# Re-spreading of layer 1 and layer 2 matmuls over the chunk slots of a PE step, with the DVE's rounding remainders reordered

A Trainium2 kernel in raw Bass, reviewed for correctness before it was run.

## The reference

~~~python
import numpy as np
import jax
import jax.numpy as jnp
def _softmax(x, axis=-1):
    return jax.nn.softmax(x, axis=axis)
def _gelu(x):
    return jax.nn.gelu(x, approximate=True)
def _silu(x):
    return jax.nn.silu(x)
def _sigmoid(x):
    return jax.nn.sigmoid(x)
def _layernorm(x, axis=-1, eps=1e-05):
    m = jnp.mean(x, axis=axis, keepdims=True)
    v = jnp.var(x, axis=axis, keepdims=True)
    return (x - m) / jnp.sqrt(v + eps)
def _scatter_add(tgt, idx, src, axis=0):
    return tgt.at[idx].add(src)
def _segment_sum(src, seg, n):
    return jax.ops.segment_sum(src, seg, n)
kernel_name = 'mk_gnn_preln_d1_gnn_r8_a14c38'
def setup_inputs(seed: int=0):
    np.random.seed(seed)
    _w = jnp.asarray
    def _rec_inputs():
        import jax
        import jax.numpy as jnp
        _gk = jax.random.key(seed)
        x = -0.000202 + 1 * jax.random.normal(jax.random.fold_in(_gk, 1), (6250, 128), jnp.float32)
        _s = jax.random.randint(jax.random.fold_in(_gk, 2), (50000,), 0, 6250, jnp.int32)
        _d = jax.random.randint(jax.random.fold_in(_gk, 3), (50000,), 0, 6250, jnp.int32)
        _loop = jnp.arange(6250, dtype=jnp.int32)
        src = jnp.concatenate([_s, _d, _loop])
        dst = jnp.concatenate([_d, _s, _loop])
        _o = jnp.argsort(dst, stable=True)
        src = src[_o]
        dst = dst[_o]
        edge_attr_128 = -8.16379e-05 + 0.999858 * jax.random.normal(jax.random.fold_in(_gk, 12), (106250, 128), jnp.float32)
        return (x, src, dst, edge_attr_128)
    x, src, dst, edge_attr_128 = _rec_inputs()
    def _L0_gnn_setup():
        import jax, jax.numpy as jnp
        import numpy as np
        N_NODES = 6250
        N_EDGES = 100000
        F_X = 128
        F_E = 128
        HIDDEN = 512
        F_OUT = 128
        key = jax.random.key(seed)
        k1, k2, k3, k4, k5, k6 = jax.random.split(key, 6)
        nodes = jax.random.normal(k1, (N_NODES, F_X), dtype=jnp.float32)
        edge_attr = jax.random.normal(k2, (N_EDGES, F_E), dtype=jnp.float32)
        senders = jax.random.randint(k3, (N_EDGES,), 0, N_NODES, dtype=jnp.int32)
        receivers = jax.random.randint(k4, (N_EDGES,), 0, N_NODES, dtype=jnp.int32)
        W1 = jax.random.normal(k5, (F_E + F_X, HIDDEN), dtype=jnp.float32) * (1.0 / np.sqrt(F_E + F_X))
        b1 = jnp.zeros((HIDDEN,), dtype=jnp.float32)
        W2 = jax.random.normal(k6, (HIDDEN, F_OUT), dtype=jnp.float32) * (1.0 / np.sqrt(HIDDEN))
        b2 = jnp.zeros((F_OUT,), dtype=jnp.float32)
        return {'nodes': nodes, 'edge_attr': edge_attr, 'senders': senders, 'receivers': receivers, 'W1': W1, 'b1': b1, 'W2': W2, 'b2': b2}
    _L0_gnn_all = _L0_gnn_setup()
    _L0_gnn_in = {k: v for k, v in _L0_gnn_all.items() if k in ('W1', 'b1', 'W2', 'b2')}
    del _L0_gnn_all
    return {'x': x, 'src': src, 'dst': dst, 'edge_attr_128': edge_attr_128, 'L0_gnn_W1': _L0_gnn_in['W1'], 'L0_gnn_b1': _L0_gnn_in['b1'], 'L0_gnn_W2': _L0_gnn_in['W2'], 'L0_gnn_b2': _L0_gnn_in['b2']}
def reference(x, src, dst, edge_attr_128, L0_gnn_W1, L0_gnn_b1, L0_gnn_W2, L0_gnn_b2):
    import jax
    import jax.numpy as jnp
    def _L0_gnn_ref(nodes, edge_attr, senders, receivers, W1, b1, W2, b2):
        import jax, jax.numpy as jnp
        import numpy as np
        N_NODES = 6250
        N_EDGES = 100000
        F_X = 128
        F_E = 128
        HIDDEN = 512
        F_OUT = 128
        agg = jax.ops.segment_sum(edge_attr, receivers, num_segments=N_NODES)
        x = jnp.concatenate([agg, nodes], axis=1)
        h = jax.nn.relu(x @ W1 + b1)
        return h @ W2 + b2
    h = jnp.maximum(_layernorm(x, axis=-1), 0.0)
    x = x + _L0_gnn_ref(h, edge_attr_128, src, dst, L0_gnn_W1, L0_gnn_b1, L0_gnn_W2, L0_gnn_b2)
    return x
_drawn_inputs = setup_inputs
def setup_inputs(seed=0):
    import zlib
    import numpy as np
    out = dict(_drawn_inputs(seed))
    spreads = {'L0_gnn_b1': (0.0, 0.1), 'L0_gnn_b2': (0.0, 0.1)}
    factors = {}
    for name, (base, spread) in spreads.items():
        noise = np.random.default_rng([zlib.crc32(name.encode()), seed]).standard_normal(out[name].shape)
        drawn = base * np.exp(spread * noise) if base else spread * noise
        out[name] = jnp.asarray(drawn.astype(out[name].dtype))
    for name, factor in factors.items():
        out[name] = (out[name] * factor).astype(out[name].dtype)
    return out
~~~

## The kernel before

This version passed the check below.

Parts that the change does not touch are left out, as marked.

~~~python
from contextlib import ExitStack
import concourse.bass as bass
from concourse import mybir
P = 128
F32 = mybir.dt.float32
F32R = mybir.dt.float32r
BF16 = mybir.dt.bfloat16
I32 = mybir.dt.int32
ALU = mybir.AluOpType
ACT = mybir.ActivationFunctionType
AX_X = mybir.AxisListType.X
G = 5
CHUNK = P * G
W = 48
SC = 7
BLOCK = 2 * P
LEAD = 6
WIDE = 512
PARTS = [(0, 2), (2, 2), (4, 3)]
BANK = [0, 1, 2, 3, 0, 1, 2, 3, 0, 1, 2, 0, 1, 2]
PLAIN = [0, 3, 2]
HALVED = [1, 2, 4, 5, 6]
POOLED = 6
APART = [[1, 2, 4, 5], [1, 4, 5]]
SINCE = [next(d for d in range(1, 15) if BANK[(i - d) % 14] == BANK[i]) for i in range(14)]
def graph_layer(nc, x, dst, edge_attr, W1, b1, W2, b2, out):
    N, F = x.shape
    E = edge_attr.shape[0]
    H = W1.shape[1]
    HT = H // P
    FULL = E // CHUNK
    REST = E - FULL * CHUNK
    KREST = REST // G
    NCH = FULL + 1
    NB = -(-N // BLOCK)
    NLAST = N - (NB - 1) * BLOCK
    STEPS = NB - 1
    CA, CB = P, NCH - P
    NWIDE = -(-N // WIDE)
    assert F == P and H == HT * P and HT == 4
    assert REST == KREST * G and 0 < KREST <= P and CHUNK % REST == 0
    assert STEPS % 2 == 0 and (STEPS - 1) * SC < NCH <= STEPS * SC and NLAST % 2 == 0
    HALF_AGG = NWIDE // 2 * WIDE
    LASTC = NCH - (STEPS - 1) * SC
    assert LASTC == 6
    def width(b):
        return NLAST // 2 if isinstance(b, int) and b == NB - 1 else P
    with ExitStack() as ctx:
        def sb(name, shape, dt=F32):
            return ctx.enter_context(nc.sbuf_tensor(name, shape, dt))
        def sem(name):
            return ctx.enter_context(nc.semaphore(name))
        edges = sb("edges", [P, 2 * SC, G * F])
        aggT = sb("aggT", [P, NWIDE * WIDE])
        hT_hi = sb("hT_hi", [P, NB * BLOCK], F32R)
# ... lines 56 to 58 left out
        relB = sb("relB", [CB, CHUNK])
        relT = sb("relT", [P, STEPS * SC, G])
        relT_h = sb("relT_h", [P, STEPS * SC, G], BF16)
        colA = sb("colA", [P, 6])
        colB = sb("colB", [CB, 6])
# ... lines 64 to 79 left out
        agg_lo = sb("agg_lo", [P, 2, BLOCK], F32R)
        w2 = sb("w2", [P, HT, F])
        b1_row = sb("b1_row", [HT, P])
        b1_col = sb("b1_col", [P, HT])
        b2_all = sb("b2_all", [P, F])
        negmean = sb("negmean", [P, 2, 2])
# ... lines 86 to 91 left out
        xn = sb("xn", [P, 2, 2, F])
        hidden = [sb(f"hidden{i}", [P, HT, BLOCK]) for i in range(2)]
        outrow = sb("outrow", [P, 2, 2 * F])
        early = [h[:, :, :].rearrange("p t n -> p (t n)").bitcast(I32) for h in hidden]
# ... lines 96 to 101 left out
        bank = [ctx.enter_context(nc.psum_tensor(f"bank{i}", [P, 512], F32)) for i in range(8)]
# ... lines 103 to 142 left out
        hT_hi_ready = sem("hT_hi_ready")
        hT_lo_ready = sem("hT_lo_ready")
        hidden_summed = sem("hidden_summed")
        hidden_ready = sem("hidden_ready")
        out_summed = sem("out_summed")
        out_copied = sem("out_copied")
        out_added = sem("out_added")
# ... lines 150 to 166 left out
        def landed(eng, s, par, q, k):
            for i, (k0, n) in enumerate(PARTS):
                if k == k0:
                    eng.wait_ge(edges_landed[par * len(PARTS) + i], 16 * (q + 1))
            if isinstance(s, int) and s == STEPS - 1 and k == LASTC - 1:
                eng.wait_ge(edges_landed[par * len(PARTS) + 2], 16 * (q + 2))
        def is_last(s):
            return isinstance(s, int) and s == STEPS - 1
        def plain(par, k):
            return k != POOLED and k not in APART[par]
        def apart_before(par, q, k):
            return q * (len(APART[0]) + len(APART[1])) + par * len(APART[0]) + APART[par].index(k)
# ... lines 179 to 190 left out
        def _(sp):
# ... lines 192 to 197 left out
            def load(s, par, i, refill=True):
                k0, n = PARTS[i]
                if refill:
                    sp.wait_ge(chunk_summed, (s - 2) * SC + k0 + n)
                sp.dma_start(edges[:, par * SC + k0:par * SC + k0 + n, :],
                             chunks_v[:, bass.ds(s * SC + k0, n), :]
                             ).then_inc(edges_landed[par * len(PARTS) + i], 16)
            def load_x(b, par, q):
                if not isinstance(q, int) or q > 0:
                    sp.wait_ge(x_landed[par], 16 * q)
                sp.dma_start(xs[:, bass.ds(b, 1), :], x_v[:, bass.ds(b, 1), :]).then_inc(x_landed[par], 16)
            def store(n, par, b=None):
                b = n if b is None else b
                sp.wait_ge(out_added, n + 1)
                w = width(b)
                if w == P:
                    sp.dma_start(out_v[:, bass.ds(b, 1), :], outrow[:, par:par + 1, :]).then_inc(stored[par], 16)
                else:
                    sp.dma_start(out_last_v, outrow[0:w, par, :]).then_inc(stored[par], 16)
            for s in range(2):
# ... lines 218 to 238 left out
            load(s, 1, 1)
            sp.wait_ge(chunk_summed, (s - 2) * SC + 6)
            sp.dma_start(edges[:, SC + 4, :], chunks_v[:, FULL - 1, :]).then_inc(edges_landed[5], 16)
            sp.wait_ge(edges_landed[5], 16 * 12)
            sp.dma_start(edges[0:KREST, SC + 5, :], rest_v).then_inc(edges_landed[5], 16)
            for b in range(s - 4, NB):
                store(b, b % 2)
# ... lines 246 to 262 left out
        def _(pool):
# ... lines 264 to 291 left out
            def finish(n, par, b, again=False):
                w = width(b)
                pool.wait_ge(out_copied, n + 1)
                pool.wait_ge(residual_ready, NB if again else b + 1)
                row = outrow[0:w, par, :]
                nc.gpsimd.tensor_tensor(row, row, xs[0:w, bass.ds(b, 1), :].rearrange("p b f -> p (b f)"),
                                        ALU.add).then_inc(out_added, 1)
            def step(s, par, q):
                landed(pool, s, par, q, 4)
                if not isinstance(s, int) or s > 0:
                    pool.wait_ge(chunk_summed, s * SC)
                take_apart(nc.gpsimd, pool, POOLED, par * SC + POOLED, s, pool_rem_ready, pool_low_ready)
                layernorm(s + 1, 1 - par)
                add_b2(s + 1)
                if not isinstance(s, int) or s >= 2:
                    finish(s - 2, par, s - 2)
            layernorm(0, 0)
# ... lines 309 to 333 left out
        def _(act):
# ... lines 335 to 341 left out
            act.dma_start(w2[:, :, :], W2.rearrange("(t p) f -> p t f", p=P)).then_inc(weights_landed, 16)
            act.dma_start(xs[0:NLAST // 2, NB - 1, :], x_last_v).then_inc(x_last_landed, 16)
            def row_of_x(b, j):
                return xs[0:width(b), bass.ds(b, 1), j * F:(j + 1) * F].rearrange("p b f -> p (b f)")
            def means(b, par):
                w = width(b)
                for j in range(2):
                    ins = nc.scalar.activation(xn[0:w, par, j, :], row_of_x(b, j), ACT.Copy, scale=-1.0 / F,
                                               accum_out=negmean[0:w, par, j:j + 1])
                ins.then_inc(means_ready, 1)
            def sum_squares(b, par):
                w = width(b)
                for j in range(2):
                    ins = nc.scalar.activation(xn[0:w, par, j, :], row_of_x(b, j), ACT.Square,
                                               bias=negmean[0:w, par, j:j + 1], accum_out=squares[0:w, par, j:j + 1])
                ins.then_inc(squares_ready, 1)
            def normalise(b, par):
                w = width(b)
                for j in range(2):
                    ins = nc.scalar.activation(
                        xn[0:w, par, j, :], xs[0:w, bass.ds(b, 1), j * F:(j + 1) * F].rearrange("p b f -> p (b f)"),
                        ACT.Relu, bias=shift[0:w, par, j:j + 1], scale=rstd[0:w, par, j:j + 1])
                ins.then_inc(xn_ready, 1)
            def h_out(b):
                w = width(b)
                act.wait_ge(h_turned, b + 1)
                nc.scalar.activation(hT_hi[:, bass.ds(b * BLOCK, 2 * w)], tr_ps[:, 0:2 * w],
                                     ACT.Copy).then_inc(hT_hi_ready, 1)
            def copy_out(n, par, b, q):
                w = width(b)
                act.wait_ge(out_summed, n + 1)
                if not isinstance(q, int) or q > 0:
                    act.wait_ge(stored[par], 16 * q)
                nc.scalar.activation(outrow[0:w, par, :], out_ps[0:w, 0:2 * F], ACT.Copy).then_inc(out_copied, 1)
            def round_agg(n, par, b, added):
                w = width(b)
                act.wait_ge(agg_added, added)
                if not isinstance(n, int) or n >= 2:
                    act.wait_ge(hidden_summed, 2 * n - 2)
                nc.scalar.activation(agg_hi[:, par, 0:2 * w].rearrange("f (j p) -> f j p", j=2),
                                     aggT[:, bass.ds(b * BLOCK, 2 * w)].rearrange("f (p j) -> f j p", j=2),
                                     ACT.Copy).then_inc(agg_hi_ready, 1)
            def relu(n, par, b, first=False):
                w = width(b)
                for t in range(HT):
                    if t % 2 == 0:
                        act.wait_ge(hidden_summed, 2 * n + t // 2 + 1)
                    if t == 0 and not first:
                        act.wait_ge(out_summed, n - 1)
                    nc.scalar.activation(hidden[par][:, t, 0:2 * w],
                                         hid_ps[t // 2][:, (t % 2) * 2 * w:(t % 2 + 1) * 2 * w], ACT.Relu,
                                         bias=b1_col[:, t:t + 1]).then_inc(hidden_ready, 1)
            def step(s, par, q):
                if is_last(s):
                    act.wait_ge(x_last_landed, 16)
                elif not isinstance(s, int) or s >= 2:
                    act.wait_ge(x_landed[1 - par], 16 * q)
                h_out(s)
                means(s + 1, 1 - par)
                act.wait_ge(means_ready, s + 2)
                if not isinstance(s, int) or s > 0:
                    round_agg(s - 1, 1 - par, s - 1, s * SC + 2)
                sum_squares(s + 1, 1 - par)
                act.wait_ge(rstd_ready, s + 2)
                if not isinstance(s, int) or s >= 2:
                    copy_out(s - 2, par, s - 2, q - 1)
                normalise(s + 1, 1 - par)
                if is_last(s):
                    round_agg(s, par, s, NCH)
                if not isinstance(s, int) or s > 0:
                    relu(s - 1, 1 - par, s - 1, first=isinstance(s, int) and s < 3)
            act.wait_ge(iota_ready, 2)
            act.wait_ge(x_first_landed, 16)
            means(0, 0)
            act.wait_ge(means_ready, 1)
            sum_squares(0, 0)
            act.wait_ge(rstd_ready, 1)
            normalise(0, 0)
            act.wait_ge(weights_landed, 64)
            nc.scalar.activation(w1_hi[:, :, :], w1[:, :, :], ACT.Copy).then_inc(w1_hi_ready, 1)
            step(0, 0, 0)
            act.wait_ge(columns_turned, 2)
            nc.scalar.activation(b1_col[:, :], hid_ps[0][:, 0:HT], ACT.Copy).then_inc(hidden_ready, HT)
            act.wait_ge(hidden_ready, HT)
            for s in (1, 2):
                step(s, s % 2, s // 2)
            with act.Fori(1, (STEPS - 2) // 2) as m:
                step(2 * m + 1, 1, m)
                step(2 * m + 2, 0, m + 1)
            step(STEPS - 1, 1, (STEPS - 1) // 2)
            h_out(NB - 1)
            copy_out(NB - 3, 0, NB - 3, (NB - 3) // 2)
            round_agg(NB - 1, 0, NB - 1, NCH)
            for b in (NB - 2, NB - 1):
                relu(b, b % 2, b)
            for b in (NB - 2, NB - 1):
                copy_out(b, b % 2, b, b // 2)
            act.wait_ge(flag_ready, 1)
            again = act.value_load(flag[0:1, 0:1], min_val=0, max_val=1)
            with act.If(again > 0):
                act.wait_ge(wide_added, NCH * NWIDE + 1)
                def again_block(n, par, b, q):
                    round_agg(n, par, b, NCH)
                    relu(n, par, b)
                    copy_out(n, par, b, q)
                with act.Fori(0, (NB - 1) // 2) as i:
                    again_block(NB + 2 * i, 1, 2 * i, i + NB // 2)
                    again_block(NB + 2 * i + 1, 0, 2 * i + 1, i + NB // 2 + 1)
                again_block(2 * NB - 1, 1, NB - 1, NB - 1)
        @block.vector
        def _(dve):
            links = [0]
            def link(ins):
                links[0] += 1
                ins.then_inc(vec_step, 1)
                dve.wait_ge(vec_step, links[0])
            def build(c, par, k):
                if not plain(par, k):
                    nc.vector.tensor_tensor(
                        onehot_h[:, HALVED.index(k), :, :], at(relT_h, c).to_broadcast([P, W, G]), iota_h[:, :, :],
                        ALU.is_equal).then_inc(onehot_ready, 1)
                    return
                hot = onehot[:, PLAIN.index(k), :, :]
                nc.vector.tensor_tensor(
                    hot, at(relT, c).rearrange("p c g -> p (c g)").unsqueeze(2).to_broadcast([P, G, W]),
                    iota[:, 0:W].unsqueeze(1).to_broadcast([P, G, W]), ALU.is_equal).then_inc(onehot_ready, 1)
            def rest_of_h(b):
                w = width(b)
                dve.wait_ge(hT_hi_ready, b + 1)
                cols = bass.ds(b * BLOCK, 2 * w)
                nc.vector.tensor_tensor(hT_lo[:, cols], tr_ps[:, 0:2 * w], hT_hi[:, cols].bitcast(F32),
                                        ALU.subtract).then_inc(hT_lo_ready, 1)
            def rest_of_agg(n, par, b):
                w = width(b)
                dve.wait_ge(agg_hi_ready, n + 1)
                split = lambda t: t.rearrange("f (j p) -> f j p", j=2)
                nc.vector.tensor_tensor(split(agg_lo[:, par, 0:2 * w]),
                                        aggT[:, bass.ds(b * BLOCK, 2 * w)].rearrange("f (p j) -> f j p", j=2),
                                        split(agg_hi[:, par, 0:2 * w].bitcast(F32)), ALU.subtract).then_inc(agg_lo_ready, 1)
            def prepare(c, s, par, q, k):
                if plain(par, k) or k == POOLED:
                    build(c, par, k)
                    return
                landed(dve, s, par, q, [k0 for k0, _ in PARTS if k0 <= k][-1])
                landed(dve, s, par, q, k)
                take_apart(nc.vector, dve, k, par * SC + k, apart_before(par, q, k), rem_ready, low_ready,
                           between=lambda: build(c, par, k))
            def add_chunk(c, base, slot, first=False):
                dve.wait_ge(chunk_summed, c + 1)
                if not first:
                    dve.wait_ge(agg_added, c)
                win = aggT[:, bass.ds(base, W)]
                nc.vector.tensor_tensor(win, chunk_ps[BANK[slot]][:, 0:W], win, ALU.add).then_inc(agg_added, 1)
            def step(s, par, q):
                last = is_last(s)
                _, bases = nc.values_load_multi_w_load_instructions(
                    base_tab[0:1, bass.ds(s, 1), :].rearrange("a s k -> a (s k)"), engines=[dve.engine], min_val=0,
                    max_val=N - 1, skip_runtime_bounds_check_because="clamped when written")
                for k in range(LASTC if last else SC):
                    c = s * SC + k
                    if k + LEAD < SC and (not last or k + LEAD < LASTC):
                        prepare(c + LEAD, s, par, q, k + LEAD)
                    elif not last and not (is_last(s + 1) and k + LEAD - SC >= LASTC):
                        prepare(c + LEAD, s + 1, 1 - par, q + par, k + LEAD - SC)
                    add_chunk(c, bases[k], par * SC + k, first=isinstance(c, int) and c == 0)
                    if k == 2:
                        rest_of_h(s)
                    if k == 3 and (not isinstance(s, int) or s >= 1):
                        rest_of_agg(s - 1, 1 - par, s - 1)
            def turned(half, done=None):
                if half == 0:
                    nc.vector.tensor_copy(relT[:, 0:P, 0:4].rearrange("p c g -> p g c"),
                                          hid_ps[0][:, :].rearrange("p (g c) -> p g c", c=P))
                    ins = nc.vector.tensor_copy(relT[:, 0:P, 4], hid_ps[1][:, 0:P])
                else:
                    ins = nc.vector.tensor_copy(relT[:, P:NCH, :].rearrange("p c g -> p g c"),
                                                out_ps[:, 0:G * CB].rearrange("p (g c) -> p g c", c=CB))
                ins.then_inc(done, 1)
            nc.vector.memset(base_tab[:, :, :], 0)
            nc.vector.memset(aggT[:, 0:HALF_AGG], 0.0).then_inc(agg_cleared, 1)
            halves = ((dstA, colA, relA), (dstB, colB, relB))
            for i, (d, col, rel) in enumerate(halves):
                dve.wait_ge(dst_landed[i], 16 * (i + 1))
                link(nc.vector.tensor_reduce(col[:, 0:1], d[:, :], AX_X, ALU.min))
                nc.vector.tensor_scalar(rel[:, :], d[:, :], col[:, 0:1], None, ALU.subtract).then_inc(rel_ready, 1)
            dve.wait_ge(rel_turned, 1)
            turned(0, rel_copied)
            dve.wait_ge(rel_copied, 1)
            dve.wait_ge(iota_ready, 2)
            build(0, 0, 0)
            link(nc.vector.tensor_copy(relT_h[:, 0:P, :], relT[:, 0:P, :]))
            for c in range(1, LEAD):
                prepare(c, 0, 0, 0, c)
            dve.wait_ge(columns_turned, 1)
            nc.vector.tensor_scalar(base_tab[:, 0:STEPS - 1, 0:SC],
                                    bases_ps[0:1, 0:(STEPS - 1) * SC].rearrange("a (s k) -> a s k", k=SC), 0.0,
                                    float(N - 1), ALU.max, ALU.min)
            nc.vector.tensor_scalar(base_tab[:, STEPS - 1, 0:LASTC], bases_ps[0:1, (STEPS - 1) * SC:NCH], 0.0,
                                    float(N - 1), ALU.max, ALU.min).then_inc(bases_ready, 1)
            dve.wait_ge(bases_ready, 1)
            dve.wait_ge(agg_cleared, 2)
            step(0, 0, 0)
            dve.wait_ge(rel_turned, 2)
            turned(1, rel_copied)
            dve.wait_ge(rel_copied, 2)
            nc.vector.tensor_copy(relT_h[:, P:NCH, :], relT[:, P:NCH, :])
            step(1, 1, 0)
            for s in range(2, 5):
                step(s, s % 2, s // 2)
            with dve.Fori(2, (STEPS - 4) // 2) as m:
                step(2 * m + 1, 1, m)
                step(2 * m + 2, 0, m + 1)
            for s in range(STEPS - 3, STEPS):
                step(s, s % 2, s // 2)
            rest_of_agg(NB - 2, (NB - 2) % 2, NB - 2)
            dve.wait_ge(constants_ready, 2)
            for (_, col, rel), lim in zip(halves, (limit[:, 0:1], limit[0:CB, 1:2])):
                nc.vector.tensor_reduce(col[:, 1:2], rel[:, :], AX_X, ALU.max)
                link(nc.vector.scalar_tensor_tensor(col[:, 3:4], col[:, 0:1], float(-SC), lim, ALU.mult, ALU.add))
                link(nc.vector.tensor_scalar(col[:, 2:3], col[:, 1:2], float(-(W - 1)), None, ALU.add))
                nc.vector.tensor_tensor(col[:, 4:5], col[:, 2:3], col[:, 3:4], ALU.max).then_inc(overrun_ready, 1)
            rest_of_h(NB - 1)
            rest_of_agg(NB - 1, (NB - 1) % 2, NB - 1)
            dve.wait_ge(columns_turned, 3)
            link(nc.vector.tensor_reduce(over[:, :], bases_ps[0:1, 0:NCH], AX_X, ALU.max))
            nc.vector.tensor_scalar(flag[:, :], over[:, :], 0.0, None, ALU.is_gt).then_inc(flag_ready, 1)
            dve.wait_ge(flag_ready, 1)
            again = dve.value_load(flag[0:1, 0:1], min_val=0, max_val=1)
            with dve.If(again > 0):
                for col, rel, d in ((colA, relA, dstA), (colB, relB, dstB)):
                    hot = edges[0:rel.shape[0], 1, 0:CHUNK]
                    nc.vector.tensor_scalar(hot, rel[:, :], float(W), None, ALU.is_ge).then_inc(wide_dst_ready, 1)
                    nc.vector.tensor_scalar(col[:, 5:6], col[:, 0:1], 1.0, None, ALU.add).then_inc(wide_dst_ready, 1)
                    dve.wait_ge(wide_dst_ready, 2 if rel is relA else 4)
                    nc.vector.scalar_tensor_tensor(rel[:, :], rel[:, :], col[:, 5:6], hot, ALU.add,
                                                   ALU.mult).then_inc(wide_rel_ready, 1)
                    dve.wait_ge(wide_rel_ready, 1 if rel is relA else 2)
                dve.wait_ge(wide_summed, 1)
                turned(0, rel_copied)
                turned(1, wide_added)
                def wide(c):
                    with dve.Fori(0, NWIDE) as j:
                        n = c * NWIDE + j
                        dve.wait_ge(wide_added, n + 1)
                        nc.vector.tensor_scalar(wide_dst[:, :], at(relT, c).rearrange("p c g -> p (c g)"),
                                                wide_base[:, bass.ds(j, 1)], None, ALU.subtract).then_inc(wide_dst_ready, 1)
                        dve.wait_ge(wide_dst_ready, 4 + n + 1)
                        nc.vector.tensor_tensor(wide_hot[:, :, :], wide_dst[:, :].unsqueeze(2).to_broadcast([P, G, WIDE]),
                                                iota[:, :].unsqueeze(1).to_broadcast([P, G, WIDE]),
                                                ALU.is_equal).then_inc(wide_hot_ready, 1)
                        dve.wait_ge(wide_summed, n + 2)
                        win = aggT[:, bass.ds(j * WIDE, WIDE)]
                        nc.vector.tensor_tensor(win, chunk_ps[0][:, :], win, ALU.add).then_inc(wide_added, 1)
                wide_base = xn[:, 0, 0, 0:NWIDE]
                for j in range(NWIDE):
                    nc.vector.memset(wide_base[:, j:j + 1], float(j * WIDE + 1)).then_inc(wide_rel_ready, 1)
                dve.wait_ge(wide_rel_ready, 2 + NWIDE)
                with dve.Fori(0, NCH) as c:
                    wide(c)
                with dve.Fori(0, (NB - 1) // 2) as i:
                    rest_of_agg(NB + 2 * i, 1, 2 * i)
                    rest_of_agg(NB + 2 * i + 1, 0, 2 * i + 1)
                rest_of_agg(2 * NB - 1, 1, NB - 1)
        @block.tensor
        def _(pe):
            def turn_rel(half, done):
                for g in range(G):
                    if half == 0:
                        o = hid_ps[0][:, g * P:(g + 1) * P] if g < 4 else hid_ps[1][:, 0:P]
                        ins = nc.tensor.transpose(o, relA[:, g:CHUNK:G], ident[:, :])
                    else:
                        ins = nc.tensor.transpose(out_ps[:, g * CB:(g + 1) * CB], relB[:, g:CHUNK:G],
                                                  ident[0:CB, 0:CB])
                ins.then_inc(done, 1)
            def turn_columns(o, i):
                nc.tensor.transpose(o[0:1, 0:P], colA[:, i:i + 1], ident[:, :])
                return nc.tensor.transpose(o[0:1, P:NCH], colB[:, i:i + 1], ident[0:CB, 0:CB])
            def sum_chunk(c, s, par, q, k):
                kp = KREST if isinstance(c, int) and c == NCH - 1 else P
                slot = par * SC + k
                landed(pe, s, par, q, k)
                pe.wait_ge(onehot_ready, c + 1)
                if isinstance(c, int) and c == 3:
                    pe.wait_ge(bases_ready, 1)
                if not isinstance(c, int) or c >= SINCE[slot]:
                    pe.wait_ge(agg_added, c - SINCE[slot] + 1)
                sums_ps = chunk_ps[BANK[slot]][:, 0:W]
                if plain(par, k):
                    for g in range(G):
                        ins = nc.tensor.matmul(sums_ps, edges[0:kp, slot, g * F:(g + 1) * F],
                                               onehot[0:kp, PLAIN.index(k), g, :], start=(g == 0), stop=(g == G - 1))
                else:
                    i = HALVED.index(k)
                    if k == POOLED:
                        pe.wait_ge(pool_low_ready, s + 1)
                    else:
                        pe.wait_ge(low_ready, apart_before(par, q, k) + 1)
                    high, middle = upper(edges[:, slot, :]), upper(rem[:, i, :])
                    for g in range(G):
                        hot, cols = onehot_h[0:kp, i, :, g], slice(g * F, (g + 1) * F)
                        nc.tensor.matmul(sums_ps, high[0:kp, cols], hot, start=(g == 0), stop=False)
                        nc.tensor.matmul(sums_ps, middle[0:kp, cols], hot, start=False, stop=False)
                        ins = nc.tensor.matmul(sums_ps, low[0:kp, i, cols], hot, start=False, stop=(g == G - 1))
                ins.then_inc(chunk_summed, 1)
            def turn_x(b, par, first=False):
                w = width(b)
                pe.wait_ge(xn_ready, b + 1)
                if not first:
                    pe.wait_ge(hT_lo_ready, b)
                for j in range(2):
                    ins = nc.tensor.transpose(tr_ps[:, j * w:(j + 1) * w], xn[0:w, par, j, :], ident[0:w, 0:w])
                ins.then_inc(h_turned, 1)
            def layer1(n, par, b):
                w = width(b)
                pe.wait_ge(agg_lo_ready, n + 1)
                for t in range(HT):
                    if t % 2 == 0:
                        pe.wait_ge(hidden_ready, n * HT + t + 2)
                    o = hid_ps[t // 2][:, (t % 2) * 2 * w:(t % 2 + 1) * 2 * w]
                    cols = slice(t * P, (t + 1) * P)
                    here = bass.ds(b * BLOCK, 2 * w)
                    products = ((w1_hi, 1, hT_hi[:, here]), (w1_hi, 1, hT_lo[:, here]), (w1_lo, 1, hT_hi[:, here]),
                                (w1_hi, 0, agg_hi[:, par, 0:2 * w]), (w1_hi, 0, agg_lo[:, par, 0:2 * w]),
                                (w1_lo, 0, agg_hi[:, par, 0:2 * w]))
                    for i, (wt, half, v) in enumerate(products):
                        ins = nc.tensor.matmul(o, wt[:, half, cols], v, start=(i == 0), stop=(i == 5))
                    if t % 2 == 1:
                        ins.then_inc(hidden_summed, 1)
            def layer2(n, par, b):
                w = width(b)
                if not isinstance(n, int) or n > 0:
                    pe.wait_ge(out_copied, n)
                for j in range(2):
                    for t in range(HT):
                        if j == 0:
                            pe.wait_ge(hidden_ready, (n + 1) * HT + t + 1)
                        ins = nc.tensor.matmul(out_ps[0:w, j * F:(j + 1) * F], hidden[par][:, t, j * w:(j + 1) * w],
                                               w2[:, t, :], start=(t == 0), stop=(t == HT - 1))
                ins.then_inc(out_summed, 1)
            def step(s, par, q):
                for k in range(LASTC if is_last(s) else SC):
                    sum_chunk(s * SC + k, s, par, q, k)
                    if k == 0:
                        turn_x(s, par, first=isinstance(s, int) and s == 0)
                    if k == 1 and (not isinstance(s, int) or s >= 2):
                        layer2(s - 2, par, s - 2)
                    if k == (LASTC if is_last(s) else SC) - 1 and (not isinstance(s, int) or s >= 1):
                        pe.wait_ge(hT_lo_ready, s)
                        layer1(s - 1, 1 - par, s - 1)
            pe.wait_ge(constants_ready, 1)
            pe.wait_ge(rel_ready, 1)
            turn_rel(0, rel_turned)
            pe.wait_ge(rel_ready, 2)
            turn_columns(bases_ps, 0).then_inc(columns_turned, 1)
            turn_rel(1, rel_turned)
            step(0, 0, 0)
            pe.wait_ge(weights_landed, 64)
            nc.tensor.transpose(hid_ps[0][:, 0:HT], b1_row[:, :], ident[0:HT, 0:HT]).then_inc(columns_turned, 1)
            pe.wait_ge(w1_ready, 1)
            step(1, 1, 0)
            pe.wait_ge(rel_copied, 2)
            step(2, 0, 1)
            with pe.Fori(1, (STEPS - 2) // 2) as m:
                step(2 * m + 1, 1, m)
                step(2 * m + 2, 0, m + 1)
            step(STEPS - 1, 1, (STEPS - 1) // 2)
            turn_x(NB - 1, 0)
            pe.wait_ge(hT_lo_ready, NB - 1)
            layer1(NB - 2, 1, NB - 2)
            layer2(NB - 3, 0, NB - 3)
            pe.wait_ge(hT_lo_ready, NB)
            layer1(NB - 1, 0, NB - 1)
            pe.wait_ge(overrun_ready, 2)
            turn_columns(bases_ps, 4).then_inc(columns_turned, 1)
            for b in (NB - 2, NB - 1):
                layer2(b, b % 2, b)
            pe.wait_ge(flag_ready, 1)
            again = pe.value_load(flag[0:1, 0:1], min_val=0, max_val=1)
            with pe.If(again > 0):
                pe.wait_ge(wide_rel_ready, 2)
                pe.wait_ge(out_copied, NB)
                turn_rel(0, rel_turned)
                turn_rel(1, wide_summed)
                def wide(c, kp):
                    with pe.Fori(0, NWIDE) as j:
                        n = c * NWIDE + j
                        pe.wait_ge(wide_landed, 16 * (c + 1))
                        pe.wait_ge(wide_hot_ready, n + 1)
                        for g in range(G):
                            ins = nc.tensor.matmul(chunk_ps[0][:, :], edges[0:kp, 0, g * F:(g + 1) * F],
                                                   wide_hot[0:kp, g, :], start=(g == 0), stop=(g == G - 1))
                        ins.then_inc(wide_summed, 1)
                with pe.Fori(0, FULL) as c:
                    wide(c, P)
                wide(FULL, KREST)
                def again_block(n, par, b):
                    layer1(n, par, b)
                    layer2(n, par, b)
                with pe.Fori(0, (NB - 1) // 2) as i:
                    again_block(NB + 2 * i, 1, 2 * i)
                    again_block(NB + 2 * i + 1, 0, 2 * i + 1)
                again_block(2 * NB - 1, 1, NB - 1)
_INS = ["x", "dst", "edge_attr_128", "L0_gnn_W1", "L0_gnn_b1", "L0_gnn_W2", "L0_gnn_b2"]
def kernel(**inputs):
    import numpy as _np
    import concourse.bacc as _bacc
    from concourse import mybir as _mybir
    from concourse.bass_utils import run_bass_kernel_spmd as _run
    nc = _bacc.Bacc("TRN2", target_bir_lowering=False, num_devices=1)
    arrays, args = {}, []
    for name in _INS:
        a = _np.ascontiguousarray(inputs[name])
        arrays[f"in_{name}"] = a
        args.append(nc.dram_tensor(f"in_{name}", a.shape, _mybir.dt.from_np(a.dtype), kind="ExternalInput").ap())
    out = nc.dram_tensor("out_rows", inputs["x"].shape, F32, kind="ExternalOutput").ap()
    graph_layer(nc, *args, out)
    r = _run(nc, [arrays], core_ids=[0])
    return r.results[0]["out_rows"]
~~~

## The change

The change breaks the long matmul bursts of the two dense layers so that the PE alternates more evenly with the edge-chunk sums. Layer 2 is issued one output half at a time after chunks 1 and 2. Layer 1 is issued as hidden tiles 0–1 after chunk 4 and tiles 2–3 after the step's last chunk. So that layer 1 can start earlier, the DVE computes the aggregate's low part after chunk 2 and the low part of the normalised nodes after chunk 3.

~~~diff
--- before.py
+++ after.py
@@ -503,11 +503,11 @@
                         prepare(c + LEAD, s, par, q, k + LEAD)
                     elif not last and not (is_last(s + 1) and k + LEAD - SC >= LASTC):
                         prepare(c + LEAD, s + 1, 1 - par, q + par, k + LEAD - SC)
                     add_chunk(c, bases[k], par * SC + k, first=isinstance(c, int) and c == 0)
-                    if k == 2:
+                    if k == 3:
                         rest_of_h(s)
-                    if k == 3 and (not isinstance(s, int) or s >= 1):
+                    if k == 2 and (not isinstance(s, int) or s >= 1):
                         rest_of_agg(s - 1, 1 - par, s - 1)
             def turned(half, done=None):
                 if half == 0:
                     nc.vector.tensor_copy(relT[:, 0:P, 0:4].rearrange("p c g -> p g c"),
@@ -650,12 +650,12 @@
                     pe.wait_ge(hT_lo_ready, b)
                 for j in range(2):
                     ins = nc.tensor.transpose(tr_ps[:, j * w:(j + 1) * w], xn[0:w, par, j, :], ident[0:w, 0:w])
                 ins.then_inc(h_turned, 1)
-            def layer1(n, par, b):
+            def layer1(n, par, b, tiles=range(HT)):
                 w = width(b)
                 pe.wait_ge(agg_lo_ready, n + 1)
-                for t in range(HT):
+                for t in tiles:
                     if t % 2 == 0:
                         pe.wait_ge(hidden_ready, n * HT + t + 2)
                     o = hid_ps[t // 2][:, (t % 2) * 2 * w:(t % 2 + 1) * 2 * w]
                     cols = slice(t * P, (t + 1) * P)
@@ -666,29 +666,36 @@
                     for i, (wt, half, v) in enumerate(products):
                         ins = nc.tensor.matmul(o, wt[:, half, cols], v, start=(i == 0), stop=(i == 5))
                     if t % 2 == 1:
                         ins.then_inc(hidden_summed, 1)
-            def layer2(n, par, b):
+            def layer2(n, par, b, slots=range(2)):
                 w = width(b)
                 if not isinstance(n, int) or n > 0:
                     pe.wait_ge(out_copied, n)
-                for j in range(2):
+                for j in slots:
                     for t in range(HT):
                         if j == 0:
                             pe.wait_ge(hidden_ready, (n + 1) * HT + t + 1)
                         ins = nc.tensor.matmul(out_ps[0:w, j * F:(j + 1) * F], hidden[par][:, t, j * w:(j + 1) * w],
                                                w2[:, t, :], start=(t == 0), stop=(t == HT - 1))
-                ins.then_inc(out_summed, 1)
+                if j == 1:
+                    ins.then_inc(out_summed, 1)
             def step(s, par, q):
                 for k in range(LASTC if is_last(s) else SC):
                     sum_chunk(s * SC + k, s, par, q, k)
                     if k == 0:
                         turn_x(s, par, first=isinstance(s, int) and s == 0)
-                    if k == 1 and (not isinstance(s, int) or s >= 2):
-                        layer2(s - 2, par, s - 2)
-                    if k == (LASTC if is_last(s) else SC) - 1 and (not isinstance(s, int) or s >= 1):
-                        pe.wait_ge(hT_lo_ready, s)
-                        layer1(s - 1, 1 - par, s - 1)
+                    if not isinstance(s, int) or s >= 2:
+                        if k == 1:
+                            layer2(s - 2, par, s - 2, slots=[0])
+                        if k == 2:
+                            layer2(s - 2, par, s - 2, slots=[1])
+                    if not isinstance(s, int) or s >= 1:
+                        if k == 4:
+                            pe.wait_ge(hT_lo_ready, s)
+                            layer1(s - 1, 1 - par, s - 1, tiles=[0, 1])
+                        if k == (min(6, LASTC - 1) if is_last(s) else 6):
+                            layer1(s - 1, 1 - par, s - 1, tiles=[2, 3])
             pe.wait_ge(constants_ready, 1)
             pe.wait_ge(rel_ready, 1)
             turn_rel(0, rel_turned)
             pe.wait_ge(rel_ready, 2)
~~~

## The check

The check is the build for the chip, then a run in the instruction-level simulator with its race detector on. The run must end, and the outputs must be finite and agree with the reference within bounds. The ways it can end:

A. it passes
B. a data race: two accesses to the same memory (SBUF, PSUM or DRAM) that nothing orders, a PSUM bank conflict among them
C. a semaphore race: a wait that different increments can meet, or an increment or clear that is not ordered with a wait and can change what the wait sees
D. deadlock or hang: instructions wait on each other for ever, whether the build finds the cycle, the simulator stops, or the run times out
E. NaN or inf turns up in an output or on the way
F. wrong values: finite, but they differ from the reference by more than the check allows
G. a read of memory that was never written or still holds another tile's data, or an access out of bounds
H. the build refuses the kernel: no space, an operand or instruction that the hardware rules do not allow, or a check of the builder such as low-precision accumulation
I. the chip stops the program with an error

## The review, before the run

Numbers used: NCH = 167, NB = 25, STEPS = 24, SC = 7, LASTC = 6. Step s sums chunks 7s to 7s+6, and the last step sums six chunks.

**Deadlock, the main risk.** DVE now stops after `add_chunk(7s+2)` in `rest_of_agg(s-1)` on `agg_hi_ready >= s`.
- ACT reaches `round_agg(s-1)` in its step s after `h_out(s)` and `means(s+1)`. It needs `agg_added >= 7s+2`, which chunks 7s and 7s+1 supply, and both precede the stop.
- `h_out(s)` needs `turn_x(s)`. PE issues that after chunk 7s, and DVE has already seen chunk 7s+2 summed.
- For n = s-1 its `hidden_summed` wait is 2s-4, met in PE step s-2.
- ACT must also have finished step s-1. Its `relu(s-2)` needs layer 1 at k = 4 and k = 6 of PE step s-1, which is earlier PE work.
- `rest_of_h(s)` at k = 3 waits on `h_out(s)`, which ACT issues before `round_agg(s-1)`. The wait at k = 3 therefore needs nothing from ACT that the stop at k = 2 did not already need.

PE at k = 4 waits for `agg_lo_ready >= s`. Nothing on that chain needs chunk 7s+5 or 7s+6. One-hots are built six chunks ahead.

Layer 2's second half now follows chunk 7s+2, so `copy_out(s-2)` also depends on the step's second edge load. SP issues that load once chunk (s-2)·7+3 is summed. The visible tail stores from block s-4 onward, so no load of step s should wait on this output.

**Counts.**
- `hidden_summed` still rises on t = 1 and t = 3, two per block.
- `out_summed` rises only under `if j == 1`: once per block for `[0]` then `[1]`, and once for the default range.
- `hidden_ready` waits are 4n+2 for tiles 0–1 and 4n+4 for tiles 2–3. They cover the previous relu's reads of `hid_ps[0]` and `hid_ps[1]`. For n = 0 the `b1_col` copy supplies 4.
- In the last step k runs 0–5, so `min(6, LASTC - 1)` is 5 and tiles 2–3 are issued. `layer1(22)` needs `hidden_ready` 90 and 92, both from `relu(21)` in ACT step 22.
- The Fori steps take the non-integer branches and issue both halves of each layer.

**PSUM.** Each accumulation group still opens and closes in one uninterrupted run. The second `start` in `out_ps` or `hid_ps` clears written bits but not the finished half's data (Trainium skill, "PSUM — Partial Sum Buffer"), as before the change. ACT reads `out_ps` only after `out_summed`, and the next block waits on `out_copied` before its first half. Relu reads `hid_ps[0]` while PE fills `hid_ps[1]`; these are different banks.

**Buffer reuse.**
- `agg_hi` and `agg_lo` are overwritten for n+2 only after `hidden_summed >= 2n+2`, so both tile pairs have read them.
- `hidden[par]` is rewritten after `out_summed >= n-1`, which now means the second half has finished.
- Layer 2's second half has no `hidden_ready` wait, but PE observed all four in the first half.
- `hidden` also backs the early integer data. `relu(0)` can start two chunks sooner, yet ACT still waits `rstd_ready >= 3` first, and layer 1 follows the DVE's setup.
- `hT_lo` for block s-1 is covered by `pe.wait_ge(hT_lo_ready, s)` before tiles 0–1; tiles 2–3 follow in PE order.

**aggT reads.** `rest_of_agg(s-1)` now follows `add_chunk(7s+2)` instead of 7s+3. That add waits `agg_added >= 7s+2`, so every earlier add is observed. The outstanding add starts near node 640(7s+2)/17 = 263.5s+75, while the block ends at 256s. For s = 1 that is about 339 against 256, and the gap grows. ACT's threshold and the overrun check are unchanged.

**Shapes, dtypes, numerics.** Operands, slices and accumulation order within each group are the same. The rerun path calls both layers with defaults and keeps its old sequence.

**Least trusted place:** the DVE stop at k = 2 together with the PE wait at k = 4, since it tightens a DVE–ACT–PE loop. Traced for s = 1, the loop body and s = 23, it only looks back.

A 91%, B 3%, C 1%, D 3%, E 0.3%, F 0.7%, G 0.3%, H 0.5%, I 0.2%

Forecast: A

## The result

The version passed the check.

## Which parts matter

Each of these was run through the same check:

- the change without its part at lines 507 to 509 (from `if k == 2:`) of the kernel before: passed the check
- the change without its part at lines 680 to 680 (from `ins.then_inc(out_summed, 1)`) of the kernel before: failed with a data race ("PsumBankConflict: PSUM bank conflict (core 0): Activation READ(bank7) and the earlier PE WRITE(bank7) both use PSUM bank 7, partitions 0-31, and nothing orders them: the earlier instruction is PE instruction #246 and engine Activation is only synchronized with PE instructions through #227. Two engines may not access one 2048-byte PSUM bank within the same 32-partition quadrant at the same time, reads included and whether or not their bytes overlap (here partitions 0-127 on PE and 0-127 on Activation): the bank is one single-ported RAM per partition and t")
- the change without its part at lines 686 to 690 (from `if k == 1 and (not isinstance(s, int) or s >= 2):`) of the kernel before: passed the check

## Why

**One increment of `out_summed` per block.** `layer2` now runs as two calls in a step: `slots=[0]` after chunk 1 and `slots=[1]` after chunk 2. Python's leftover `j` is 0 after the first call and 1 after the second, so `if j == 1:` lets only the second call raise `out_summed`. The default `range(2)`, used in the tail and the rerun, also ends with `j` at 1. ACT's `act.wait_ge(out_summed, n + 1)` in `copy_out` therefore still means that both halves of `out_ps` are written.

The run without this guard decides the point. It failed with a PSUM bank conflict between an Activation read and PE instruction #246, with Activation synchronized only through #227.

Those numbers can be counted, if transposes and matmuls alone are numbered, from 1:
- The set-up before step 0 has 12 instructions: 5 + 2 + 5 transposes.
- Step 0 has 85 chunk matmuls and 2 transposes, which makes 99.
- The transpose of `b1_row` makes 100.
- Step 1 has 75 chunk matmuls, 2 transposes and 24 for `layer1(0)`, which makes 201.
- In step 2, chunk 0 has 5, `turn_x` has 2 and chunk 1 has 15, which makes 223.
- The first half of `layer2(0)` ends at 227. Chunk 2 adds 15, and the second half ends at 246.

So without the guard the first half's increment satisfied `copy_out(0)`, and nothing ordered ACT's read of the bank with the second half's writes. The numbering rule is an inference, but both printed numbers fit it.

The same count protects `hidden[par]`. `relu` waits `out_summed >= n - 1` before it overwrites the buffer, and that value now stands for the second half of the older block.

**Operands of the second half.** `slots=[1]` skips `pe.wait_ge(hidden_ready, (n + 1) * HT + t + 1)`, which sits under `if j == 0`. PE has already passed all four waits in the first half. Issuing the halves in the other order would lose both this and the meaning of the guard (not run).

**PE's wait at k = 4.** In DVE order, `rest_of_agg(s-1)` follows `add_chunk` of chunk 7s+2, which needs that chunk summed. In PE order, the wait on `agg_lo_ready` inside `layer1` follows chunk 7s+4. Of PE's work, the holder needs, on the lines shown, only what precedes the waiter. ACT's `round_agg(s-1)` asks for `agg_added >= 7s+2`, which the adds of 7s and 7s+1 complete.

The run that kept the old DVE order also passed: there the holder follows chunk 7s+3, still ahead of PE's wait. The DVE swap is thus not needed to pass this check. With the old DVE order, tiles 0–1 issued before chunk 7s+3 would close a cycle (not run).

**Both tile pairs in every step from step 1 on.** `hidden_summed` rises after t = 1 and t = 3, whichever call issues them. The last step has k from 0 to 5, and `min(6, LASTC - 1)` gives 5. A bare 6 would skip tiles 2–3 there and leave `hidden_summed` one short from then on (not run).

**Interleaving in PSUM.** Every accumulation group opens and closes without another group between in its bank. The run that put the layers back in their old places, with the rest kept, passed too. The split is an issue-order choice, and the default arguments keep the old count.

**Not settled.** The runs show nothing about speed. The rerun branch behind `again > 0` keeps its order by reading; nothing printed shows whether the check entered it. Lines left out hide the declarations of `out_ps` and `hid_ps`; that bank 7 is `out_ps` rests on the count above.

## On a chip

The pass does not show whether the finer alternation shortens the PE's time on a chip; nothing shown measures it. The Trainium skill's "PSUM — Partial Sum Buffer" says that a real bank collision lets the run finish with status 1004 and possibly wrong data, so the single `out_summed` increment matters there as well.

## The review in hindsight

The forecast was right. The step that decided it was "`out_summed` rises only under `if j == 1`: once per block for `[0]` then `[1]`, and once for the default range". The run without that guard is the only one of the three that failed, and it failed with the unordered read of the output bank that the count rules out.

The ranking was less apt. The review named deadlock the main risk, though it gave a data race the same 3%, and called "the DVE stop at k = 2 together with the PE wait at k = 4" the least trusted place. The run with the old DVE order passed, so that place had at least one chunk of slack. The guard was listed as a count, and the PSUM paragraph said that ACT reads `out_ps` only after `out_summed`; the two were not joined into what an early increment would release.

## What to carry to other kernels

When a producer is split into several calls, check that its completion semaphore still rises once per unit the consumer counts, and only after the last part. An extra increment need not hang anything; in the run without the guard it left a read of a PSUM bank unordered with the second part's writes. Check as well which waits only the first part performs, and that the parts are always issued in that order.
